# Cross-attention with routed experts: projections, values and merge split into smaller pieces, with a re-spaced step schedule around the single shared PSUM bank

A Trainium2 kernel in Tile, reviewed for correctness before it was run.

## The reference

~~~python
import numpy as np
import jax
import jax.numpy as jnp
def _softmax(x, axis=-1):
    return jax.nn.softmax(x, axis=axis)
def _gelu(x):
    return jax.nn.gelu(x, approximate=True)
def _silu(x):
    return jax.nn.silu(x)
def _sigmoid(x):
    return jax.nn.sigmoid(x)
def _layernorm(x, axis=-1, eps=1e-05):
    m = jnp.mean(x, axis=axis, keepdims=True)
    v = jnp.var(x, axis=axis, keepdims=True)
    return (x - m) / jnp.sqrt(v + eps)
def _scatter_add(tgt, idx, src, axis=0):
    return tgt.at[idx].add(src)
def _segment_sum(src, seg, n):
    return jax.ops.segment_sum(src, seg, n)
kernel_name = 'mk_flamingo_gated_d1_seqx_r4_651f52'
def setup_inputs(seed: int=0):
    np.random.seed(seed)
    _w = jnp.asarray
    def _rec_inputs():
        import jax
        import jax.numpy as jnp
        _rk = jax.random.key(seed)
        x = 7.22e-05 + 1 * jax.random.normal(jax.random.fold_in(_rk, 1), (8, 256, 512), jnp.float32)
        _lenS = 256 - jax.random.randint(jax.random.fold_in(_rk, 7), (8,), 0, max(1, 256 // 4) + 1, jnp.int32)
        _lenS2 = 256 - jax.random.randint(jax.random.fold_in(_rk, 8), (8,), 0, max(1, 256 // 4) + 1, jnp.int32)
        _ctx_2048P = jax.random.normal(jax.random.fold_in(_rk, 11), (8, 16, 512), jnp.float32)
        _ctx_2048c = jax.random.dirichlet(jax.random.fold_in(_rk, 511), 0.3 * jnp.ones((16,), jnp.float32), (8, 256))
        _ctx_2048t = jnp.einsum('bsk,bkd->bsd', _ctx_2048c, _ctx_2048P)
        _ctx_2048t = _ctx_2048t * jax.lax.rsqrt(jnp.mean(jnp.square(_ctx_2048t)) + 1e-12) * 0.953939
        ctx_2048 = 4.13588e-05 + 0.999923 * (_ctx_2048t + 0.3 * jax.random.normal(jax.random.fold_in(_rk, 611), (8, 256, 512), jnp.float32))
        _g = jax.random.normal(jax.random.fold_in(_rk, 9001), (2, 1), jnp.float32)
        _g = jnp.sign(_g) * jnp.maximum(jnp.abs(_g), 1.0) + (_g == 0) * 1.0
        g_xattn = _g[0]
        g_ffn = _g[1]
        return (x, ctx_2048, g_xattn, g_ffn)
    x, ctx_2048, g_xattn, g_ffn = _rec_inputs()
    def _L0_xattn_setup():
        import jax, jax.numpy as jnp
        import numpy as np
        B, D, N, H = (4, 256, 512, 16)
        HD = D // H
        def rotate_half(x):
            x1 = x[..., 0::2]
            x2 = x[..., 1::2]
            return jnp.stack((-x2, x1), axis=-1).reshape(x.shape)
        def apply_cached_rotary_emb(freqs, t):
            return t * freqs[0] + rotate_half(t) * freqs[1]
        key = jax.random.key(seed)
        ks = jax.random.split(key, 13)
        s = 1.0 / np.sqrt(D)
        inp = {'query': jax.random.normal(ks[0], (B, D, N), jnp.float32), 'key': jax.random.normal(ks[1], (B, D, N), jnp.float32), 'value': jax.random.normal(ks[2], (B, D, N), jnp.float32), 'encoding': jax.random.normal(ks[3], (2, 1, 1, N, HD), jnp.float32), 'Wq': jax.random.normal(ks[4], (D, D), jnp.float32) * s, 'bq': jax.random.normal(ks[5], (D,), jnp.float32) * s, 'Wk': jax.random.normal(ks[6], (D, D), jnp.float32) * s, 'bk': jax.random.normal(ks[7], (D,), jnp.float32) * s, 'Wv': jax.random.normal(ks[8], (D, D), jnp.float32) * s, 'bv': jax.random.normal(ks[9], (D,), jnp.float32) * s, 'Wm': jax.random.normal(ks[10], (D, D), jnp.float32) * s, 'bm': jax.random.normal(ks[11], (D,), jnp.float32) * s}
        return inp
    _L0_xattn_all = _L0_xattn_setup()
    _L0_xattn_in = {k: v for k, v in _L0_xattn_all.items() if k in ('encoding', 'Wq', 'bq', 'Wk', 'bk', 'Wv', 'bv', 'Wm', 'bm')}
    del _L0_xattn_all
    def _L0_ffn_setup():
        import jax, jax.numpy as jnp
        import numpy as np
        B, S, D, M, E, K = (4, 512, 512, 1024, 8, 2)
        def _routed_moe(x, gate_w, w0, w1, wo):
            T = x.shape[0]
            logits = jnp.einsum('td,de->te', x, gate_w)
            top_logits, top_idx = jax.lax.top_k(logits, K)
            top_w = jax.nn.softmax(top_logits, axis=-1)
            cw = jnp.zeros((T, E), dtype=x.dtype).at[jnp.arange(T)[:, None], top_idx].add(top_w)
            out = jnp.zeros_like(x)
            for e in range(E):
                h = jax.nn.silu(x @ w0[e]) * (x @ w1[e])
                out = out + cw[:, e:e + 1] * (h @ wo[e])
            return out
        key = jax.random.key(seed)
        ks = jax.random.split(key, 5)
        inputs = jax.random.normal(ks[0], (B, S, D), dtype=jnp.float32)
        gate_w = jax.random.normal(ks[1], (D, E), dtype=jnp.float32) * D ** (-0.5)
        w0 = jax.random.normal(ks[2], (E, D, M), dtype=jnp.float32) * D ** (-0.5)
        w1 = jax.random.normal(ks[3], (E, D, M), dtype=jnp.float32) * D ** (-0.5)
        wo = jax.random.normal(ks[4], (E, M, D), dtype=jnp.float32) * M ** (-0.5)
        decoder_segment_ids = jax.random.randint(jax.random.fold_in(key, 1), (B, S), 0, 2).astype(jnp.int32)
        decoder_positions = jnp.tile(jnp.arange(S, dtype=jnp.int32)[None, :], (B, 1))
        return {'inputs': inputs, 'gate_w': gate_w, 'w0': w0, 'w1': w1, 'wo': wo, 'decoder_segment_ids': decoder_segment_ids, 'decoder_positions': decoder_positions}
    _L0_ffn_all = _L0_ffn_setup()
    _L0_ffn_in = {k: v for k, v in _L0_ffn_all.items() if k in ('gate_w', 'w0', 'w1', 'wo', 'decoder_segment_ids', 'decoder_positions')}
    del _L0_ffn_all
    return {'x': x, 'ctx_2048': ctx_2048, 'g_xattn': g_xattn, 'g_ffn': g_ffn, 'L0_xattn_encoding': _L0_xattn_in['encoding'], 'L0_xattn_Wq': _L0_xattn_in['Wq'], 'L0_xattn_bq': _L0_xattn_in['bq'], 'L0_xattn_Wk': _L0_xattn_in['Wk'], 'L0_xattn_bk': _L0_xattn_in['bk'], 'L0_xattn_Wv': _L0_xattn_in['Wv'], 'L0_xattn_bv': _L0_xattn_in['bv'], 'L0_xattn_Wm': _L0_xattn_in['Wm'], 'L0_xattn_bm': _L0_xattn_in['bm'], 'L0_ffn_gate_w': _L0_ffn_in['gate_w'], 'L0_ffn_w0': _L0_ffn_in['w0'], 'L0_ffn_w1': _L0_ffn_in['w1'], 'L0_ffn_wo': _L0_ffn_in['wo'], 'L0_ffn_decoder_segment_ids': _L0_ffn_in['decoder_segment_ids'], 'L0_ffn_decoder_positions': _L0_ffn_in['decoder_positions']}
def reference(x, ctx_2048, g_xattn, g_ffn, L0_xattn_encoding, L0_xattn_Wq, L0_xattn_bq, L0_xattn_Wk, L0_xattn_bk, L0_xattn_Wv, L0_xattn_bv, L0_xattn_Wm, L0_xattn_bm, L0_ffn_gate_w, L0_ffn_w0, L0_ffn_w1, L0_ffn_wo, L0_ffn_decoder_segment_ids, L0_ffn_decoder_positions):
    import jax
    import jax.numpy as jnp
    def _L0_xattn_ref(query, key, value, encoding, Wq, bq, Wk, bk, Wv, bv, Wm, bm):
        import jax, jax.numpy as jnp
        import numpy as np
        B, D, N, H = (4, 256, 512, 16)
        HD = D // H
        def rotate_half(x):
            x1 = x[..., 0::2]
            x2 = x[..., 1::2]
            return jnp.stack((-x2, x1), axis=-1).reshape(x.shape)
        def apply_cached_rotary_emb(freqs, t):
            return t * freqs[0] + rotate_half(t) * freqs[1]
        b, d_model, n = query.shape
        def proj(W, bias, x):
            return jnp.einsum('oi,bin->bon', W, x) + bias[None, :, None]
        q = proj(Wq, bq, query).reshape(b, HD, H, n)
        k = proj(Wk, bk, key).reshape(b, HD, H, n)
        v = proj(Wv, bv, value).reshape(b, HD, H, n)
        q = jnp.transpose(apply_cached_rotary_emb(encoding, jnp.transpose(q, (0, 2, 3, 1))), (0, 3, 1, 2))
        k = jnp.transpose(apply_cached_rotary_emb(encoding, jnp.transpose(k, (0, 2, 3, 1))), (0, 3, 1, 2))
        scores = jnp.einsum('bdhn,bdhm->bhnm', q, k) / np.float32(np.sqrt(HD))
        prob = jax.nn.softmax(scores, axis=-1)
        x = jnp.einsum('bhnm,bdhm->bdhn', prob, v)
        out = jnp.einsum('oi,bin->bon', Wm, x.reshape(b, d_model, n)) + bm[None, :, None]
        return out
    def _L0_ffn_ref(inputs, gate_w, w0, w1, wo, decoder_segment_ids, decoder_positions):
        import jax, jax.numpy as jnp
        import numpy as np
        B, S, D, M, E, K = (4, 512, 512, 1024, 8, 2)
        def _routed_moe(x, gate_w, w0, w1, wo):
            T = x.shape[0]
            logits = jnp.einsum('td,de->te', x, gate_w)
            top_logits, top_idx = jax.lax.top_k(logits, K)
            top_w = jax.nn.softmax(top_logits, axis=-1)
            cw = jnp.zeros((T, E), dtype=x.dtype).at[jnp.arange(T)[:, None], top_idx].add(top_w)
            out = jnp.zeros_like(x)
            for e in range(E):
                h = jax.nn.silu(x @ w0[e]) * (x @ w1[e])
                out = out + cw[:, e:e + 1] * (h @ wo[e])
            return out
        b, s, d = inputs.shape
        x = inputs.reshape(b * s, d)
        out = _routed_moe(x, gate_w, w0, w1, wo)
        return out.reshape(b, s, d)
    x = x + jnp.tanh(g_xattn[0]) * _L0_xattn_ref(_layernorm(x, axis=-1), ctx_2048, ctx_2048, L0_xattn_encoding, L0_xattn_Wq, L0_xattn_bq, L0_xattn_Wk, L0_xattn_bk, L0_xattn_Wv, L0_xattn_bv, L0_xattn_Wm, L0_xattn_bm)
    x = x + jnp.tanh(g_ffn[0]) * _L0_ffn_ref(_layernorm(x, axis=-1), L0_ffn_gate_w, L0_ffn_w0, L0_ffn_w1, L0_ffn_wo, L0_ffn_decoder_segment_ids, L0_ffn_decoder_positions)
    return x
_drawn_inputs = setup_inputs
def setup_inputs(seed=0):
    import zlib
    import numpy as np
    out = dict(_drawn_inputs(seed))
    spreads = {}
    factors = {}
    for name, (base, spread) in spreads.items():
        noise = np.random.default_rng([zlib.crc32(name.encode()), seed]).standard_normal(out[name].shape)
        drawn = base * np.exp(spread * noise) if base else spread * noise
        out[name] = jnp.asarray(drawn.astype(out[name].dtype))
    for name, factor in factors.items():
        out[name] = (out[name] * factor).astype(out[name].dtype)
    return out
~~~

## The kernel before

This version passed the check below.

Parts that the change does not touch are left out, as marked.

~~~python
from contextlib import ExitStack
import concourse.bass as bass
import concourse.tile as tile
from concourse import mybir
from concourse.masks import make_identity
from concourse._compat import with_exitstack
FP = mybir.dt.float32
AF = mybir.ActivationFunctionType
ALU = mybir.AluOpType
AX = mybir.AxisListType
PSUM = bass.MemoryType.PSUM
P = 128
B, C, N = 8, 256, 512
H, HD = 16, 16
HG = P // HD
NG = H // HG
SLOT = 32
NS = P // SLOT
CC = C // P
NCH = N // P
UNITS = 2 * NG
E, M = 8, 1024
DC = N // P
MC = M // P
NT = B * CC
TOK = B * C
EPS = 1e-5
CAP = 544
HALF = CAP // 2
CT = CAP // P
AHEAD, EARLY, LATE = 6, 432, 160
CAPS = [EARLY + LATE] + [CAP] * (E - 1)
ROWS = -(-max(c + -(-(TOK - c) // P) * P for c in CAPS) // P) * P
ROW = N + 1 + E
NOBODY = 1 << 20
I32 = mybir.dt.int32
SGN, MASK, BQ, BQ2, BK, BK2, BM, GATES, REV, NCOLS = 0, 1, 9, 11, 13, 15, 17, 19, 21, 29
NOVER = -(-(TOK - CAP) // P)
# ... lines 39 to 58 left out
):
    nc = tc.nc
    const = ctx.enter_context(tc.tile_pool(name="const", bufs=1))
    keep = ctx.enter_context(tc.tile_pool(name="keep", bufs=1))
    xres = {}
    taken = keep.tile([P, E], FP, tag="taken", name="taken")
    all_tiles = [P, E, NOVER]
    there = keep.tile(all_tiles, FP, tag="there", name="there")
    lefts = keep.tile(all_tiles, FP, tag="lefts", name="lefts")
    starts = keep.tile(all_tiles, FP, tag="starts", name="starts")
    n_over = keep.tile([P, 1], FP, tag="n_over", name="n_over")
    n_over_i = keep.tile([P, 1], I32, tag="n_over_i", name="n_over_i")
    ident = const.tile([P, P], FP, tag="ident", name="ident")
    make_identity(nc, ident)
    neg_half = const.tile([P, CC], FP, tag="neg_half", name="neg_half")
    nc.gpsimd.memset(neg_half, -0.5)
    col = const.tile([P, NCOLS], FP, tag="col", name="col")
    tg = const.tile([P, 2], FP, tag="tg", name="tg")
    tbm = const.tile([P, CC], FP, tag="tbm", name="tbm")
    gw = const.tile([P, DC, E], FP, tag="gw", name="gw")
    rev_w = col[:, REV : REV + E].unsqueeze(1).to_broadcast([P, CC, E])
    def steps(name, n, first, step, down=0):
        whole = const.tile([P, n], I32, tag=f"{name}_i", name=f"{name}_i")
        nc.gpsimd.iota(whole, [[step, n]], base=first, channel_multiplier=down)
        t = const.tile([P, n], FP, tag=name, name=name)
# ... lines 84 to 86 left out
    over = const.tile([P, E, NOVER], FP, tag="over", name="over")
# ... lines 88 to 98 left out
    before = const.tile([P, P], FP, tag="before", name="before")
    nc.gpsimd.memset(before, 1.0)
    nc.gpsimd.affine_select(before, before, [[1, P]], ALU.is_gt, 0.0, base=0, channel_multiplier=-1)
    ones = const.tile([P, P], FP, tag="ones", name="ones")
    nc.gpsimd.memset(ones, 1.0)
    nc.gpsimd.memset(taken, 0.0)
    spare = const.tile([P, 2, NS], FP, tag="spare", name="spare")
# ... lines 106 to 116 left out
    spare_col = const.tile([P, 2], FP, tag="spare_col", name="spare_col")
    nc.vector.tensor_reduce(spare_col, spare, AX.X, ALU.add)
    half_col = const.tile([P, 2], FP, tag="half_col", name="half_col")
    dram = ctx.enter_context(tc.tile_pool(name="dram", bufs=1, space=bass.MemoryType.DRAM))
    rows = dram.tile([E * ROWS, ROW], FP, tag="rows", name="rows")
    out_rows = out.rearrange("b c n -> (b c) n")
    class Norm:
        def __init__(self, pool, part, srcs):
            self.srcs = srcs
            self.mv = pool.tile([P, CC, 2], FP, tag="mv" + part, name="mv")
            self.st = [pool.tile([P, 6], FP, tag=f"st{part}{c}", name="st") for c in range(CC)]
            self.rstd = pool.tile([P, CC], FP, tag="rstd" + part, name="rstd")
            self.less = pool.tile([P, CC], FP, tag="less" + part, name="less")
# ... lines 130 to 140 left out
    w_even = ctx.enter_context(tc.tile_pool(name="w_even", bufs=1))
    def load_matrix(pool, name, src, e):
        t = pool.tile([P, src.shape[1], src.shape[3]], FP, tag=name, name=name)
# ... lines 144 to 152 left out
    def wait_for(ins, others, reason):
        for other in others:
            tc.add_manual_dep(
# ... lines 156 to 163 left out
    class Rows:
        def __init__(self, pool, at, n_rows):
            self.n_rows, self.turned = n_rows, 0
            self.tiles = tiles_of(n_rows)
            self.xt = pool.tile([P, len(self.tiles), ROW], FP, tag="xt", name="xt")
            self.hT = pool.tile([P, DC, n_rows], FP, tag="hT", name="hT")
# ... lines 170 to 174 left out
            self.ids = [self.xt[:n, j, N : N + 1].bitcast(I32) for j, n in self.tiles]
        def turn(self, get, copy):
            if self.turned == len(self.tiles):
                return
# ... lines 179 to 181 left out
            for d in range(DC):
                nc.tensor.transpose(
                    pt[:, d * P : d * P + n], self.xt[:n, j, d * P : (d + 1) * P], ident[:n, :n]
                )
            copy(
                self.hT[:, :, j * P : j * P + n],
                pt.rearrange("p (d t) -> p d t", d=DC)[:, :, :n],
            )
        def turn_all(self, get, copy):
            while self.turned < len(self.tiles):
                self.turn(get, copy)
        def weights(self, e):
            return self.xt[:, :, N + 1 + e : N + 2 + e]
        def residuals(self, ys):
            self.ys = ys
            for y, at in zip(ys, self.ids):
                gather = nc.gpsimd.indirect_dma_start(
                    out=y[: at.shape[0], :],
                    out_offset=None,
                    in_=out_rows,
                    in_offset=bass.IndirectOffsetOnAxis(ap=at, axis=0),
                    bounds_check=TOK - 1,
                    oob_is_err=False,
                )
                wait_for(gather.ins, sent, "sums of the experts so far")
        def hidden(self, wg, wu, pool, sg_pool, blocks, get, later):
            self.act = pool.tile([P, MC, self.n_rows], FP, tag="act", name="act")
            step = self.n_rows // blocks
            for lo in range(0, self.n_rows, step):
                for mc in range(MC):
                    gu = get()
                    for ps, w in zip(gu, (wg, wu)):
                        for d in range(DC):
                            nc.tensor.matmul(
                                ps[:, :step],
                                lhsT=w[:, d, mc * P : (mc + 1) * P],
                                rhs=self.hT[:, d, lo : lo + step],
                                start=(d == 0),
                                stop=(d == DC - 1),
                            )
                            if ps is gu[1] and d == DC - 1:
                                later(self.gate, sg_pool, gu, mc, lo, step)
                            yield
        def gate(self, sg_pool, gu, mc, lo, step):
            sg = sg_pool.tile([P, step], FP, tag="sg", name="sg")
            nc.scalar.activation(sg, gu[0][:, :step], AF.Silu)
            nc.vector.tensor_tensor(
                self.act[:, mc, lo : lo + step], sg, gu[1][:, :step], ALU.mult
            )
        def project(self, wout, wt, get):
# ... lines 232 to 234 left out
            for j, n in self.tiles[-1:] + self.tiles[:-1]:
                po, y = get(), self.ys[j]
                parts = 1 if n > P // 2 else 2 if n > P // 4 else 4
                space, w = P // parts, N // parts
                for mc in range(MC):
                    for i in range(parts):
                        nc.tensor.matmul(
                            po[i * space : i * space + n, :w],
                            lhsT=self.act[:, mc, j * P : j * P + n],
                            rhs=wout[:, mc, i * w : (i + 1) * w],
                            start=(mc == 0),
                            stop=(mc == MC - 1),
                        )
                    if mc < MC - 1:
                        yield
                for i in range(parts):
# ... lines 251 to 270 left out
                yield
    def at_once(fn, *args):
        fn(*args)
    with ExitStack() as fill:
        att, prep, ps_att = ExitStack(), ExitStack(), ExitStack()
        xp = att.enter_context(tc.tile_pool(name="att_x", bufs=3))
        wp = att.enter_context(tc.tile_pool(name="att_w", bufs=1))
        p1 = att.enter_context(tc.tile_pool(name="att_1", bufs=1))
        p2 = att.enter_context(tc.tile_pool(name="att_2", bufs=2))
        p4 = att.enter_context(tc.tile_pool(name="att_4", bufs=4))
        r1 = prep.enter_context(tc.tile_pool(name="prep_1", bufs=1, side="right"))
        r2 = prep.enter_context(tc.tile_pool(name="prep_2", bufs=2, side="right"))
        r4 = prep.enter_context(tc.tile_pool(name="prep_4", bufs=4, side="right"))
        ps_s = fill.enter_context(tc.tile_pool(name="ps_s", bufs=3, space=PSUM, side="right"))
        ps_1 = ps_att.enter_context(tc.tile_pool(name="ps_1", bufs=1, space=PSUM))
        nobody = wp.tile([P, ROW], FP, tag="nobody", name="nobody")
        nc.gpsimd.memset(nobody, 0.0)
        nc.gpsimd.memset(nobody[:, N : N + 1].bitcast(I32), NOBODY)
        vones = [
            wp.tile([P, NCH, H, 2 * HD], FP, tag=f"vones{i}", name=f"vones{i}") for i in range(2)
        ]
        for t in vones:
            nc.gpsimd.memset(t[:, :, :, HD:], 1.0)
        nms = [wp.tile([P, NCH, P], FP, tag=f"nm{par}", name=f"nm{par}") for par in range(2)]
        for t in nms:
            nc.gpsimd.memset(t, 0.0)
        def clear(e):
            at, rest = e * ROWS, CAPS[e] - CT * P
            nc.sync.dma_start(
                out=rows[at : at + CT * P, :].rearrange("(r p) c -> p r c", p=P),
                in_=nobody.unsqueeze(1).to_broadcast([P, CT, ROW]),
            )
            nc.sync.dma_start(out=rows[at + CT * P : at + CAPS[e], :], in_=nobody[:rest, :])
        def load_x(b):
            for c in range(CC):
                t = xp.tile([P, N], FP, tag=f"x{c}", name=f"x{b}_{c}")
                nc.sync.dma_start(out=t, in_=x[b, c * P : (c + 1) * P, :])
                xres[b * CC + c] = t
        def load_ctx(b):
            t = r2.tile([P, CC, N], FP, tag="ctx", name=f"ctx{b}")
            nc.sync.dma_start(out=t, in_=kv[b].rearrange("(c p) n -> p c n", p=P))
            return t
        def weight(name, src, shape, pool=r1):
            t = pool.tile(shape, FP, tag=name, name=name)
            nc.sync.dma_start(out=t, in_=src)
            return t
        def square(name, src, pool=r1):
            return weight(name, src.rearrange("(c p) o -> p c o", p=P), [P, CC, C], pool)
        ctxs = {}
        ctxs[0] = load_ctx(0)
        wk_s = square("wk", wk)
        load_x(0)
        nc.sync.dma_start(out=col, in_=cols)
        wq_s = square("wq", wq)
        f = weight("f", enc.rearrange("f p n -> p f n"), [P, 2, N])
        wv_s = square("wv", wv)
        bv_s = weight("bv", bv.rearrange("(g p) -> p g", p=P), [P, CC])
        wm_s = square("wm", wm, wp)
        nc.sync.dma_start(out=gw, in_=gate_w.rearrange("(c p) e -> p c e", p=P))
        nc.scalar.activation(tg, col[:, GATES : GATES + 2], AF.Tanh)
        nc.vector.tensor_scalar(f[:, 1, :], f[:, 1, :], col[:, SGN : SGN + 1], None, ALU.mult)
        for par in range(2):
            nc.vector.tensor_reduce(
                half_col[:, par : par + 1], col[:, MASK + par : MASK + HG : 2], AX.X, ALU.add
            )
        nc.vector.tensor_scalar(half_col, half_col, float(HD**0.5), None, ALU.mult)
        def bank():
            return ps_1.tile([P, N], FP, tag="m", name="m")
        def constant_bias():
            ps = bank()
            for c in range(CC):
                for g in range(NG):
                    nc.tensor.matmul(
                        ps[:, c : c + 1],
                        lhsT=wm_s[:, g, c * P : (c + 1) * P],
# ... lines 346 to 348 left out
                    )
            nc.vector.tensor_tensor(tbm, ps[:, :CC], col[:, BM : BM + CC], ALU.add)
            nc.vector.tensor_scalar(tbm, tbm, tg[:, 0:1], None, ALU.mult)
        xns, straight, turned, qs, ks, keys = {}, {}, {}, {}, {}, {}
        qas, es, avs_, outs, ats, pays, logit = {}, {}, {}, {}, {}, {}, {}
        norms = {}
        def query_stats(b, c):
            if c == 0:
                norms[b] = Norm(p2, "q", [xres[b * CC + c2] for c2 in range(CC)])
            norms[b].stats(c)
        def query_norm(b):
            xns[b] = r1.tile([P, CC, N], FP, tag="xn", name=f"xn{b}")
            norms[b].scales()
            for c in range(CC):
                norms[b].apply(nc.gpsimd if b else nc.vector, xns[b][:, c, :], c)
        def loads(b):
            load_x(b)
            ctxs[b] = load_ctx(b)
        def turn(b, name, g):
            src, w, bias = (xns[b], wq_s, BQ) if name == "q" else (ctxs[b], wk_s, BK)
            ps = bank()
            for c in range(CC):
                nc.tensor.matmul(
                    ps,
                    lhsT=w[:, c, g * P : (g + 1) * P],
                    rhs=src[:, c, :],
                    start=(c == 0),
                    stop=(c == CC - 1),
                )
            t = r4.tile([P, N], FP, tag="straight", name="straight")
            nc.scalar.activation(t, ps, AF.Identity, bias=col[:, bias + g : bias + g + 1])
            swapped = r4.tile([P, N], FP, tag="swapped", name="swapped")
            for i in range(2):
                nc.sync.dma_start(out=swapped[i::2, :], in_=t[1 - i :: 2, :])
            straight[b, name, g], turned[b, name, g] = t, swapped
        def rotate(b, name, g):
            eng = nc.vector if (b, name, g) == (0, "k", 0) else nc.gpsimd
            t, swapped = straight.pop((b, name, g)), turned.pop((b, name, g))
            a = r1.tile([P, N], FP, tag=f"a{name}", name="a")
            eng.tensor_tensor(a, t, f[:, 0, :], ALU.mult)
            eng.tensor_tensor(swapped, swapped, f[:, 1, :], ALU.mult)
            if name == "q":
                qs[b, g] = p1.tile([P, N], FP, tag=f"q{g}", name="q")
                eng.tensor_tensor(qs[b, g], a, swapped, ALU.add)
                return
            eng.tensor_tensor(a, a, swapped, ALU.add)
            for par in range(2):
                t = p1.tile([P, N], FP, tag=f"k{g}{par}", name="k")
# ... lines 397 to 399 left out
                    half_col[:, par : par + 1],
                    spare_col[:, par : par + 1],
                    ALU.mult,
                    ALU.add,
                )
                ks[UNITS * b + 2 * g + par] = t
        def values(b, mp):
            ps = bank()
            for i in range(2):
                mc = 2 * mp + i
                for c in range(CC):
                    nc.tensor.matmul(
                        ps[:, i * C : (i + 1) * C],
                        lhsT=ctxs[b][:, c, mc * P : (mc + 1) * P],
                        rhs=wv_s[:, c, :],
                        start=(c == 0),
                        stop=(c == CC - 1),
                    )
            for i in range(2):
                nc.scalar.copy(
                    vones[b % 2][:, 2 * mp + i, :, :HD],
                    ps[:, i * C : (i + 1) * C].rearrange("p (h d) -> p h d", d=HD),
                )
        def slot(j):
            return slice(j * SLOT, (j + 1) * SLOT)
        def spare_of(u):
            return HD * (1 - u % 2)
        def scores(u, i, jp):
            q, k = qs[u // UNITS, u // 2 % 2], ks[u]
            nm = nms[u % 2]
            ps = ps_s.tile([P, 2, N], FP, tag="s", name="s")
            for j in range(2):
                sl = slot(2 * jp + j)
                nc.tensor.matmul(
                    ps[:, j, :],
                    lhsT=q[sl, i * P : (i + 1) * P],
# ... lines 436 to 438 left out
                )
            at = 2 * jp * SLOT + spare_of(u)
            nc.vector.tensor_reduce(
                nm[:, i, at : at + SLOT + 1 : SLOT], ps, AX.X, ALU.max, negate=True
            )
        def lower(u):
            nm = nms[u % 2]
            ps = bank()
            for i in range(NCH):
                nc.tensor.transpose(ps[:, i * P : (i + 1) * P], nm[:, i, :], ident)
            qa = p2.tile([P, N], FP, tag="qa", name="qa")
            nc.vector.tensor_tensor(qa, ps, qs[u // UNITS, u // 2 % 2], ALU.add)
            qas[u] = qa
        def exponentials(u, mc, jp):
            if (u, mc) not in es:
                es[u, mc] = p4.tile([P, NS, N], FP, tag="e", name="e")
            ps = ps_s.tile([P, 2, N], FP, tag="s", name="s")
            for j in range(2):
                sl = slot(2 * jp + j)
                nc.tensor.matmul(
                    ps[:, j, :],
                    lhsT=ks[u][sl, mc * P : (mc + 1) * P],
                    rhs=qas[u][sl, :],
                    start=True,
                    stop=True,
                )
            nc.scalar.activation(
                es[u, mc][:, 2 * jp : 2 * jp + 2, :], ps, AF.Exp, scale=float(HD**-0.5)
            )
        def attend(u, mc):
            b, g, par = u // UNITS, u // 2 % 2, u % 2
            if mc == 0:
                avs_[u] = ps_1.tile([P, N], FP, tag="av", name="av")
            e = es.pop((u, mc))
            for j in range(NS):
                nc.tensor.matmul(
                    avs_[u][slot(j), :],
                    lhsT=vones[b % 2][:, mc, g * HG + 2 * j + par, :],
                    rhs=e[:, j, :],
                    start=(mc == 0),
                    stop=(mc == NCH - 1),
                )
            if mc == NCH - 1:
                t = p1.tile([P, N], FP, tag="avs", name="avs")
                nc.scalar.copy(t, avs_[u])
                avs_[u] = t
        def normalise(u):
            b, g, par = u // UNITS, u // 2 % 2, u % 2
            t = avs_.pop(u)
            ps = bank()
            for i in range(NCH):
                nc.tensor.transpose(ps[:, i * P : (i + 1) * P], t[:, i * P : (i + 1) * P], ident)
            by = ps.rearrange("p (i j d) -> p i j d", i=NCH, d=SLOT)
            rec = p2.tile([P, NCH, NS], FP, tag="rec", name="rec")
            nc.vector.reciprocal(rec, by[:, :, :, HD])
            if par == 0:
                outs[b, g] = p2.tile([P, NCH, NS, 2, HD], FP, tag="o", name="o")
            nc.vector.tensor_tensor(
                outs[b, g][:, :, :, par, :],
                by[:, :, :, :HD],
                rec.unsqueeze(3).to_broadcast([P, NCH, NS, HD]),
                ALU.mult,
            )
        def turn_back(b, g):
            o = outs.pop((b, g))
            ps = bank()
            for i in range(NCH):
                nc.tensor.transpose(
                    ps[:, i * P : (i + 1) * P], o[:, i].rearrange("p j q d -> p (j q d)"), ident
                )
            ats[b, g] = p1.tile([P, N], FP, tag=f"at{g}", name="at")
            nc.scalar.copy(ats[b, g], ps)
        def merge(b, c):
            x_t = xres[b * CC + c]
            ps = bank()
            for g in range(NG):
                nc.tensor.matmul(
                    ps,
                    lhsT=wm_s[:, g, c * P : (c + 1) * P],
                    rhs=ats[b, g],
                    start=(g == 0),
                    stop=(g == NG - 1),
                )
            t = p2.tile([P, N], FP, tag="mrg", name="mrg")
            nc.scalar.activation(t, ps, AF.Identity, bias=tbm[:, c : c + 1], scale=tg[:, 0:1])
            (nc.vector if b == B - 1 else nc.gpsimd).tensor_tensor(x_t, x_t, t, ALU.add)
            nc.sync.dma_start(out=out[b, c * P : (c + 1) * P, :], in_=x_t)
        def token_stats(b, c):
            if c == 0:
                norms[b] = Norm(p2, "t", [xres.pop(b * CC + c2) for c2 in range(CC)])
            norms[b].stats(c)
            if c == CC - 1:
                norms[b].scales()
        def token_norm(b, c):
            if c == 0:
                pays[b] = p1.tile([P, CC, ROW], FP, tag="pay", name="pay")
            norms[b].apply(nc.vector, pays[b][:, c, :N], c)
        hTs = {}
        def token_turn(b, c):
            pt = bank()
            for d in range(DC):
                nc.tensor.transpose(
                    pt[:, d * P : (d + 1) * P], pays[b][:, c, d * P : (d + 1) * P], ident
                )
            hTs[c] = p2.tile([P, DC, P], FP, tag="hT", name="hT")
            nc.scalar.copy(hTs[c], pt.rearrange("p (d t) -> p d t", d=DC))
        def small(name, shape, dtype=FP):
            return p2.tile(shape, dtype, tag=name, name=name)
        def wide(a):
            return a.unsqueeze(2).to_broadcast([P, CC, E])
        def top(name, vals):
            m = small(f"m{name}", [P, CC])
# ... lines 551 to 553 left out
            nc.vector.tensor_tensor(eq, eq, rev_w, ALU.mult)
            at_ = small(f"at{name}", [P, CC])
            nc.vector.tensor_reduce(at_, eq, AX.X, ALU.max)
            hot = small(f"hot{name}", [P, CC, E])
            nc.vector.tensor_tensor(hot, rev_w, wide(at_), ALU.is_equal)
            return m, hot
        def choose(b):
            lg = bank()
            for c in range(CC):
                hT = hTs.pop(c)
                for d in range(DC):
                    nc.tensor.matmul(
                        lg[:, c * E : (c + 1) * E],
                        lhsT=hT[:, d, :],
# ... lines 568 to 573 left out
            logit[b] = (logits, *top("1", logits))
        def choose_second(b):
            logits, m1, hot1 = logit.pop(b)
            rest = small("rest", [P, CC, E])
            nc.vector.scalar_tensor_tensor(rest, hot1, -3.0e38, logits, ALU.mult, ALU.add)
            m2, hot2 = top("2", rest)
            r = small("r", [P, CC])
            nc.vector.tensor_tensor(r, m2, m1, ALU.subtract)
# ... lines 582 to 584 left out
            logit[b] = hot1, hot2, r, both
        def route(b):
            hot1, hot2, r, both = logit.pop(b)
            pay = pays.pop(b)
            cnt = bank()
            for c in range(CC + 1):
                for c2 in range(min(c + 1, CC)):
                    nc.tensor.matmul(
                        cnt[:, c * E : (c + 1) * E],
                        lhsT=before if c2 == c else ones,
                        rhs=both[:, c2, :],
                        start=(c2 == 0),
# ... lines 597 to 600 left out
            nc.vector.reciprocal(den, den)
            nc.vector.tensor_scalar(den, den, tg[:, 1:2], None, ALU.mult)
            nc.vector.tensor_tensor(r, r, den, ALU.mult)
            wts = small("wts", [P, CC, E])
# ... lines 605 to 613 left out
            logit[b] = hot1, hot2, pay, counts
        def send(b):
            hot1, hot2, pay, counts = logit.pop(b)
            place = small("place", [P, CC, E])
# ... lines 618 to 625 left out
            for k, hot in enumerate((hot1, hot2)):
                nc.vector.tensor_tensor(hot, hot, place, ALU.mult)
                at = small(f"at_{k}", [P, CC])
                nc.vector.tensor_reduce(at, hot, AX.X, ALU.add)
                at_i = small(f"at_i{k}", [P, CC], I32)
                nc.vector.tensor_copy(at_i, at)
                for c in range(CC):
                    ins = nc.gpsimd.indirect_dma_start(
# ... lines 634 to 642 left out
                    scatters.append(ins)
        beside = {}
        def do(step, place, fn, *args):
            beside.setdefault((step, place), []).append((fn, args))
        per_batch = UNITS * NCH
        LAG = NCH + 1
        for b in range(B):
            t = b * per_batch
            if b:
                do(t - 19, 1, loads, b)
                for c in range(CC):
                    do(t - 17, 1 + c, query_stats, b, c)
                do(t - 17, 2, query_norm, b)
                for i, (name, g) in zip((-12, -11, -4, -3), (("k", 0), ("q", 0), ("k", 1), ("q", 1))):
                    do(t + i, 2, turn, b, name, g)
                for i, (name, g) in zip((-4, -3, 4, 5), (("k", 0), ("q", 0), ("k", 1), ("q", 1))):
                    do(t + i, 2, rotate, b, name, g)
            for mp in range(2):
                do(t + mp + (0 if b else 2), 2, values, b, mp)
            for w in range(UNITS):
                u = UNITS * b + w
                s = t + w * NCH
                for mc in range(NCH):
                    do(s + LAG + 1 + mc, 1, attend, u, mc)
                do(s + NCH, 1, lower, u)
                if u + 1 < UNITS * B:
                    do(s + LAG + 5, 2, normalise, u)
                    if w % 2:
                        do(s + LAG + 6, 2, turn_back, b, w // 2)
            if b + 1 == B:
                break
            s = t + per_batch + LAG + 3
            do(s, 2, merge, b, 0)
            do(s + 1, 2, merge, b, 1)
            for c in range(CC):
                do(s + 2, 1 + c, token_stats, b, c)
                do(s + 3, 1 + c, token_norm, b, c)
                do(s + 5 + c, 1, token_turn, b, c)
            rest = (11, 2), (12, 1), (13, 1), (14, 1)
            if b + 2 == B:
                rest = (8, 2), (9, 1), (10, 1), (11, 1)
            for at, fn in zip(rest, (choose, choose_second, route, send)):
                do(s + at[0], at[1], fn, b)
        do(-4, 2, turn, 0, "k", 0)
        for c in range(CC):
            do(-4, 2, query_stats, 0, c)
        do(-4, 2, query_norm, 0)
        do(-4, 2, turn, 0, "q", 0)
        do(-3, 0, rotate, 0, "k", 0)
        do(-3, 0, rotate, 0, "q", 0)
        do(0, 2, turn, 0, "k", 1)
        do(1, 2, turn, 0, "q", 1)
        do(3, 2, rotate, 0, "k", 1)
        do(3, 2, rotate, 0, "q", 1)
        do(7, 2, constant_bias)
        for e in range(E):
            do(2 * e, 0, clear, e)
        do(2 * per_batch, 0, lambda: firsts.append(matrices(0, w_even)))
        n_steps = B * per_batch
        early = {}
        t = AHEAD * per_batch + per_batch + LAG + 3
        def start_early():
            prep.close()
            pool = fill.enter_context(tc.tile_pool(name="early", bufs=1, side="right"))
            early["pool"] = pool
            early["sg"] = fill.enter_context(tc.tile_pool(name="early_sg", bufs=2, side="right"))
            nc.vector.tensor_scalar(taken[:, 0:1], taken[:, 0:1], float(EARLY), None, ALU.max)
            early["rows"] = Rows(pool, 0, EARLY)
            early["y"] = [
                pool.tile([P, N], FP, tag=f"y{j}", name="y") for j, _ in early["rows"].tiles
            ]
            for y in early["y"]:
                nc.vector.memset(y, 0.0)
        do(t - 1, 1, start_early)
        for at in ((t + 4, 2), (t + 5, 2), (t + 7, 1), (t + 9, 2)):
            do(*at, lambda: early["rows"].turn(bank, nc.scalar.copy))
        held = []
        holding = [True]
        def later(fn, *args):
            held.append((fn, args))
            if not holding[0]:
                flush()
        def flush():
            while held:
                fn, args = held.pop(0)
                fn(*args)
        def pair():
            ps = ps_s.tile([P, 2, N], FP, tag="s", name="s")
            return ps[:, 0, :], ps[:, 1, :]
        def early_work():
            wg, wu, wout = firsts[0]
# ... lines 734 to 739 left out
        with tc.manual_schedule():
            for t in range(min(k[0] for k in beside), max(k[0] for k in beside) + 1):
                for place in range(3):
                    for fn, args in beside.pop((t, place), ()):
                        fn(*args)
                    if place == 2:
                        continue
                    t2 = t - LAG
                    if 0 <= t2 < n_steps:
                        if t < n_steps:
# ... lines 750 to 756 left out
            work = early_work()
            go(1)
            normalise(UNITS * B - 1)
            go(2)
            turn_back(b, NG - 1)
            go(1)
            merge(b, 0)
            go(1)
            merge(b, 1)
            for c in range(CC):
                token_stats(b, c)
            for c in range(CC):
                token_norm(b, c)
            go(7)
            token_turn(b, 0)
            go(1)
            token_turn(b, 1)
            go(1)
            choose(b)
            choose_second(b)
            go(4)
            route(b)
            send(b)
            holding[0] = False
            flush()
            att.close()
            ps_att.close()
            w_odd = ctx.enter_context(tc.tile_pool(name="w_odd", bufs=1, reuse_waits="tile"))
# ... lines 785 to 791 left out
        loop_p = ctx.enter_context(tc.tile_pool(name="loop", bufs=1))
        ps_x = ctx.enter_context(tc.tile_pool(name="ps_x", bufs=2, space=PSUM))
        def get_x():
            return ps_x.tile([P, N], FP, tag="pt", name="pt")
        n_over_v = nc.values_load(n_over_i[0:1, 0:1], min_val=0, max_val=E * NOVER)
        with tc.For_i(0, n_over_v, 1):
            rank = loop_p.tile(all_tiles, FP, tag="rank", name="rank")
            nc.vector.tensor_tensor(rank, there, ahead.rearrange("p (e k) -> p e k", e=E), ALU.mult)
            best = loop_p.tile([P, 1], FP, tag="best", name="best")
# ... lines 801 to 803 left out
            def pick(name, values):
                picked = loop_p.tile(all_tiles, FP, tag="picked", name="picked")
                nc.vector.tensor_tensor(picked, rank, values, ALU.mult)
                t = loop_p.tile([P, 1], FP, tag=name, name=name)
                nc.vector.tensor_reduce(t, picked, AX.XY, ALU.add)
                return t
            n_left = pick("n_left", lefts)
            where = loop_p.tile([P, 2], I32, tag="where", name="where")
# ... lines 812 to 817 left out
            hot = loop_p.tile([P, E], FP, tag="hot", name="hot")
# ... lines 819 to 822 left out
            wt = loop_p.tile([P, 1, 1], FP, tag="wt", name="wt")
            nc.vector.tensor_tensor(hot, hot, r.xt[:, 0, N + 1 :], ALU.mult)
            nc.vector.tensor_reduce(wt, hot.unsqueeze(1), AX.X, ALU.add)
            valid = loop_p.tile([P, 1], FP, tag="valid", name="valid")
            nc.vector.tensor_tensor(valid, row, n_left, ALU.is_lt)
            number_f = loop_p.tile([P, 1], FP, tag="number_f", name="number_f")
# ... lines 829 to 834 left out
            r.ids = [loop_p.tile([P, 1], I32, tag="number_i", name="number_i")]
            nc.vector.tensor_copy(r.ids[0], number_f)
            y = loop_p.tile([P, N], FP, tag="y", name="y")
# ... lines 838 to 844 left out
        late_p = ctx.enter_context(tc.tile_pool(name="late", bufs=1, reuse_waits="tile"))
        fx = ctx.enter_context(tc.tile_pool(name="fx", bufs=2, reuse_waits="tile"))
# ... lines 847 to 854 left out
    actp = ctx.enter_context(tc.tile_pool(name="act", bufs=1))
    sgp = ctx.enter_context(tc.tile_pool(name="sg", bufs=3))
    yp = ctx.enter_context(tc.tile_pool(name="y", bufs=1))
    y_all = [yp.tile([P, N], FP, tag=f"y{i}", name=f"y{i}") for i in range(2 * (CT + 1))]
    for y in y_all:
        tc.keep_in_program_order(nc.vector.memset(y, 0.0))
    ps_gu = ctx.enter_context(tc.tile_pool(name="ps_gu", bufs=2, space=PSUM, side="right"))
    ps_o = ctx.enter_context(tc.tile_pool(name="ps_o", bufs=2, space=PSUM, side="right"))
    def some_ys(n):
        ys = [y_all.pop(0) for _ in range(n)]
        y_all.extend(ys)
        return ys
    def expert(ws_e, r, wt, blocks, after):
        wg, wu, wout = ws_e
        r.residuals(some_ys(len(r.tiles)))
        def gu():
            return [ps_gu.tile([P, N], FP, tag=name, name=name) for name in ("g", "u")]
# ... lines 872 to 874 left out
        for _ in r.project(wout, wt, lambda: ps_o.tile([P, N], FP, tag="po", name="po")):
            if after and len(sent) != n:
                n = len(sent)
                after.turn(get_x, nc.vector.tensor_copy)
        if after:
            after.turn_all(get_x, nc.vector.tensor_copy)
# ... lines 881 to 887 left out
def kernel(**inputs):
# ... lines 889 to 891 left out
    get = {k: np.asarray(v) for k, v in inputs.items()}
    pair = np.arange(HD) ^ 1
    def by_head(a):
        a = np.swapaxes(a.reshape(*a.shape[:-1], HD, H), -1, -2)
        return a.reshape(*a.shape[:-2], C), a[..., pair].reshape(*a.shape[:-2], C)
    wq, wq2 = by_head(get["L0_xattn_Wq"].T)
    wk, wk2 = by_head(get["L0_xattn_Wk"].T)
# ... lines 899 to 902 left out
    bk, bk2 = by_head(get["L0_xattn_bk"])
    enc = get["L0_xattn_encoding"].reshape(2, N, HD).transpose(0, 2, 1)
    cols = np.zeros((P, NCOLS), np.float32)
    cols[:, SGN] = np.where(np.arange(P) % 2 == 0, -1.0, 1.0)
    cols[np.arange(P), MASK + np.arange(P) // HD] = HD**-0.5
    for at, v in ((BQ, bq), (BQ2, bq2), (BK, bk), (BK2, bk2)):
        cols[:, at : at + NG] = v.reshape(NG, P).T
    cols[:, BM : BM + CC] = get["L0_xattn_bm"].reshape(CC, P).T
    cols[:, GATES] = get["g_xattn"][0]
    cols[:, GATES + 1] = get["g_ffn"][0]
    cols[:, REV : REV + E] = np.arange(E, 0, -1)
    arrays = {
        "x": get["x"],
# ... lines 916 to 922 left out
        "enc": np.tile(enc, (1, HG, 1)),
        "bv": bv,
        "cols": cols,
        "gate_w": get["L0_ffn_gate_w"],
        "w0": get["L0_ffn_w0"],
# ... lines 928 to 932 left out
    for name, a in arrays.items():
        a = np.ascontiguousarray(a)
        sent[f"in_{name}"] = a
        args.append(
            nc.dram_tensor(
# ... lines 938 to 940 left out
    args.append(nc.dram_tensor("out_x", (B, C, N), FP, kind="ExternalOutput").ap())
    with tile.TileContext(nc) as tc:
        gated_cross_attention_moe(tc, *args)
    r = run_bass_kernel_spmd(nc, [sent], core_ids=[0])
    return r.results[0]["out_x"]
~~~

## The change

Nearly all side work of the attention phase goes through one PSUM bank, so a long matmul group plus its evacuation holds up the score and exponential stream. The change cuts the query/key projections and the output merge into two column halves, and the value projection into one chunk per call. Each piece gets its own step, except that batch 0's value chunks go two to a step. Normalise and turn-back move one place earlier, and the routing steps are spread out, so that each use of the bank is short and adjacent uses overlap less.

~~~diff
--- before.py
+++ after.py
@@ -363,25 +363,30 @@
                 norms[b].apply(nc.gpsimd if b else nc.vector, xns[b][:, c, :], c)
         def loads(b):
             load_x(b)
             ctxs[b] = load_ctx(b)
-        def turn(b, name, g):
+        def turn(b, name, g, cols):
             src, w, bias = (xns[b], wq_s, BQ) if name == "q" else (ctxs[b], wk_s, BK)
-            ps = bank()
+            ps = bank()[:, cols]
             for c in range(CC):
                 nc.tensor.matmul(
                     ps,
                     lhsT=w[:, c, g * P : (g + 1) * P],
-                    rhs=src[:, c, :],
+                    rhs=src[:, c, cols],
                     start=(c == 0),
                     stop=(c == CC - 1),
                 )
-            t = r4.tile([P, N], FP, tag="straight", name="straight")
-            nc.scalar.activation(t, ps, AF.Identity, bias=col[:, bias + g : bias + g + 1])
+            if cols.start == 0:
+                t = r4.tile([P, N], FP, tag="straight", name="straight")
+                straight[b, name, g] = t
+            t = straight[b, name, g]
+            nc.scalar.activation(t[:, cols], ps, AF.Identity, bias=col[:, bias + g : bias + g + 1])
+            if cols.stop < N:
+                return
             swapped = r4.tile([P, N], FP, tag="swapped", name="swapped")
             for i in range(2):
                 nc.sync.dma_start(out=swapped[i::2, :], in_=t[1 - i :: 2, :])
-            straight[b, name, g], turned[b, name, g] = t, swapped
+            turned[b, name, g] = swapped
         def rotate(b, name, g):
             eng = nc.vector if (b, name, g) == (0, "k", 0) else nc.gpsimd
             t, swapped = straight.pop((b, name, g)), turned.pop((b, name, g))
             a = r1.tile([P, N], FP, tag=f"a{name}", name="a")
@@ -402,25 +407,21 @@
                     ALU.mult,
                     ALU.add,
                 )
                 ks[UNITS * b + 2 * g + par] = t
-        def values(b, mp):
-            ps = bank()
-            for i in range(2):
-                mc = 2 * mp + i
-                for c in range(CC):
-                    nc.tensor.matmul(
-                        ps[:, i * C : (i + 1) * C],
-                        lhsT=ctxs[b][:, c, mc * P : (mc + 1) * P],
-                        rhs=wv_s[:, c, :],
-                        start=(c == 0),
-                        stop=(c == CC - 1),
-                    )
-            for i in range(2):
-                nc.scalar.copy(
-                    vones[b % 2][:, 2 * mp + i, :, :HD],
-                    ps[:, i * C : (i + 1) * C].rearrange("p (h d) -> p h d", d=HD),
-                )
+        def values(b, mc):
+            ps = bank()[:, :C]
+            for c in range(CC):
+                nc.tensor.matmul(
+                    ps,
+                    lhsT=ctxs[b][:, c, mc * P : (mc + 1) * P],
+                    rhs=wv_s[:, c, :],
+                    start=(c == 0),
+                    stop=(c == CC - 1),
+                )
+            nc.scalar.copy(
+                vones[b % 2][:, mc, :, :HD], ps.rearrange("p (h d) -> p h d", d=HD)
+            )
         def slot(j):
             return slice(j * SLOT, (j + 1) * SLOT)
         def spare_of(u):
             return HD * (1 - u % 2)
@@ -507,21 +508,28 @@
                     ps[:, i * P : (i + 1) * P], o[:, i].rearrange("p j q d -> p (j q d)"), ident
                 )
             ats[b, g] = p1.tile([P, N], FP, tag=f"at{g}", name="at")
             nc.scalar.copy(ats[b, g], ps)
-        def merge(b, c):
+        merged = {}
+        def merge(b, c, cols):
             x_t = xres[b * CC + c]
-            ps = bank()
+            ps = bank()[:, cols]
             for g in range(NG):
                 nc.tensor.matmul(
                     ps,
                     lhsT=wm_s[:, g, c * P : (c + 1) * P],
-                    rhs=ats[b, g],
+                    rhs=ats[b, g][:, cols],
                     start=(g == 0),
                     stop=(g == NG - 1),
                 )
-            t = p2.tile([P, N], FP, tag="mrg", name="mrg")
-            nc.scalar.activation(t, ps, AF.Identity, bias=tbm[:, c : c + 1], scale=tg[:, 0:1])
+            if cols.start == 0:
+                merged[c] = p2.tile([P, N], FP, tag="mrg", name="mrg")
+            t = merged[c]
+            nc.scalar.activation(
+                t[:, cols], ps, AF.Identity, bias=tbm[:, c : c + 1], scale=tg[:, 0:1]
+            )
+            if cols.stop < N:
+                return
             (nc.vector if b == B - 1 else nc.gpsimd).tensor_tensor(x_t, x_t, t, ALU.add)
             nc.sync.dma_start(out=out[b, c * P : (c + 1) * P, :], in_=x_t)
         def token_stats(b, c):
             if c == 0:
@@ -645,57 +653,64 @@
         def do(step, place, fn, *args):
             beside.setdefault((step, place), []).append((fn, args))
         per_batch = UNITS * NCH
         LAG = NCH + 1
+        whole = slice(0, N)
+        halves = slice(0, N // 2), slice(N // 2, N)
+        group_turns = ("k", 0), ("q", 0), ("k", 1), ("q", 1)
         for b in range(B):
             t = b * per_batch
             if b:
                 do(t - 19, 1, loads, b)
                 for c in range(CC):
                     do(t - 17, 1 + c, query_stats, b, c)
                 do(t - 17, 2, query_norm, b)
-                for i, (name, g) in zip((-12, -11, -4, -3), (("k", 0), ("q", 0), ("k", 1), ("q", 1))):
-                    do(t + i, 2, turn, b, name, g)
-                for i, (name, g) in zip((-4, -3, 4, 5), (("k", 0), ("q", 0), ("k", 1), ("q", 1))):
-                    do(t + i, 2, rotate, b, name, g)
-            for mp in range(2):
-                do(t + mp + (0 if b else 2), 2, values, b, mp)
+                first = (-12, -10, -4, -2) if b == 1 else (-14, -12, -4, -2)
+                for i, name_g in zip(first, group_turns):
+                    for h, cols in enumerate(halves):
+                        do(t + i + h, 2, turn, b, *name_g, cols)
+                for i, name_g in zip((-4, -3, 4, 5), group_turns):
+                    do(t + i, 2, rotate, b, *name_g)
+            at = (2, 2, 3, 3) if b == 0 else (-8, -7, 0, 1) if b == 1 else (-10, -9, 0, 1)
+            for mc, i in enumerate(at):
+                do(t + i, 2, values, b, mc)
             for w in range(UNITS):
                 u = UNITS * b + w
                 s = t + w * NCH
                 for mc in range(NCH):
                     do(s + LAG + 1 + mc, 1, attend, u, mc)
                 do(s + NCH, 1, lower, u)
                 if u + 1 < UNITS * B:
-                    do(s + LAG + 5, 2, normalise, u)
+                    do(s + LAG + 5, 1, normalise, u)
                     if w % 2:
-                        do(s + LAG + 6, 2, turn_back, b, w // 2)
+                        do(s + LAG + 6, 1, turn_back, b, w // 2)
             if b + 1 == B:
                 break
             s = t + per_batch + LAG + 3
-            do(s, 2, merge, b, 0)
-            do(s + 1, 2, merge, b, 1)
             for c in range(CC):
-                do(s + 2, 1 + c, token_stats, b, c)
-                do(s + 3, 1 + c, token_norm, b, c)
-                do(s + 5 + c, 1, token_turn, b, c)
-            rest = (11, 2), (12, 1), (13, 1), (14, 1)
+                for h, cols in enumerate(halves):
+                    do(s + 2 * c + h, 2, merge, b, c, cols)
+                do(s + 4, 1 + c, token_stats, b, c)
+                do(s + 5, 1 + c, token_norm, b, c)
+            rest = (9, 1), (11, 1), (13, 1), (14, 1), (17, 1), (18, 1)
             if b + 2 == B:
-                rest = (8, 2), (9, 1), (10, 1), (11, 1)
-            for at, fn in zip(rest, (choose, choose_second, route, send)):
+                rest = (6, 2), (7, 2), (8, 2), (9, 1), (10, 2), (11, 1)
+            for c in range(CC):
+                do(s + rest[c][0], rest[c][1], token_turn, b, c)
+            for at, fn in zip(rest[CC:], (choose, choose_second, route, send)):
                 do(s + at[0], at[1], fn, b)
-        do(-4, 2, turn, 0, "k", 0)
+        do(-4, 2, turn, 0, "k", 0, whole)
         for c in range(CC):
             do(-4, 2, query_stats, 0, c)
         do(-4, 2, query_norm, 0)
-        do(-4, 2, turn, 0, "q", 0)
+        do(-4, 2, turn, 0, "q", 0, whole)
         do(-3, 0, rotate, 0, "k", 0)
         do(-3, 0, rotate, 0, "q", 0)
-        do(0, 2, turn, 0, "k", 1)
-        do(1, 2, turn, 0, "q", 1)
+        do(0, 2, turn, 0, "k", 1, whole)
+        do(1, 2, turn, 0, "q", 1, whole)
         do(3, 2, rotate, 0, "k", 1)
         do(3, 2, rotate, 0, "q", 1)
-        do(7, 2, constant_bias)
+        do(10, 2, constant_bias)
         for e in range(E):
             do(2 * e, 0, clear, e)
         do(2 * per_batch, 0, lambda: firsts.append(matrices(0, w_even)))
         n_steps = B * per_batch
@@ -713,9 +728,9 @@
             ]
             for y in early["y"]:
                 nc.vector.memset(y, 0.0)
         do(t - 1, 1, start_early)
-        for at in ((t + 4, 2), (t + 5, 2), (t + 7, 1), (t + 9, 2)):
+        for at in ((t + 4, 2), (t + 5, 2), (t + 9, 2), (t + 11, 2)):
             do(*at, lambda: early["rows"].turn(bank, nc.scalar.copy))
         held = []
         holding = [True]
         def later(fn, *args):
@@ -759,11 +774,11 @@
             normalise(UNITS * B - 1)
             go(2)
             turn_back(b, NG - 1)
             go(1)
-            merge(b, 0)
+            merge(b, 0, whole)
             go(1)
-            merge(b, 1)
+            merge(b, 1, whole)
             for c in range(CC):
                 token_stats(b, c)
             for c in range(CC):
                 token_norm(b, c)
~~~

## The check

The check is the build for the chip, then a run in the instruction-level simulator with its race detector on. The run must end, and the outputs must be finite and agree with the reference within bounds. The ways it can end:

A. it passes
B. a data race: two accesses to the same memory (SBUF, PSUM or DRAM) that nothing orders, a PSUM bank conflict among them
C. a semaphore race: a wait that different increments can meet, or an increment or clear that is not ordered with a wait and can change what the wait sees
D. deadlock or hang: instructions wait on each other for ever, whether the build finds the cycle, the simulator stops, or the run times out
E. NaN or inf turns up in an output or on the way
F. wrong values: finite, but they differ from the reference by more than the check allows
G. a read of memory that was never written or still holds another tile's data, or an access out of bounds
H. the build refuses the kernel: no space, an operand or instruction that the hardware rules do not allow, or a check of the builder such as low-precision accumulation
I. the chip stops the program with an error

## The review, before the run

**Shared bank.** `ps_1` has `bufs=1`, and each call still takes one tile tagged `m`. `bank()[:, cols]` stays within 512 fp32 columns. A `start=True` in the second half clears written-bits for the whole bank (the Trainium skill's PSUM page). The first half was a different, already evacuated tile, so nothing is lost. PSUM remains 6 + 1 + 1 = 8 banks.

**Halves.** `cols.start == 0` creates the tile and `cols.stop < N` returns early. The swap DMAs and the residual add therefore run only after both halves. `whole` satisfies the first condition and not the second, so it creates the tile and does not return early. Both halves write disjoint columns of `straight` and `mrg`.

**`straight`/`swapped`, 4 slots.** With t = 16b, projections start at t-14, -12, -4, -2 and rotations run at t-4, -3, +4, +5. The next batch's k0 at t+2 reuses the slot freed at t-4, and its q0 at t+4 the one freed at t-3. Safe. Second halves at -13, -11, -3, -1 all precede their rotations.

**`xn`, 1 slot.** The last read is now step t-1, place 2, the same cell as `query_norm(b+1)`. The reader was appended by an earlier `b`, so it runs first.

**`vones[b % 2]`.** The last `attend` of batch b-2 is at t-11. The earliest `values` is at t-10. Chunks 2 and 3 at t and t+1 precede `attend` at t+8 and t+9. For b = 0, steps 2 and 3 precede step 6.

**`ctx`, 2 slots.** The load at t-19 reuses a tile last read at t-31.

**`x`, 3 slots.** `loads(b+3)` falls at t+29, place 1. `token_norm(b, 1)` now reads the old tile at t+29, place 2, later in program order. The sync queue waits for the vector engine. No vector work before that point needs a DMA queued behind those loads: the next swap DMAs come later in place 2, and scores at t+29 use keys rotated by t+21. So there is no cycle. The passing version already held such a forward wait: `query_norm(1)` at -1 against the projection of q1 at step 1.

**`pay`, 1 slot.** `send(b-1)` is at s+2 and `token_norm(b)` at s+5. For b = 6 the shorter list still runs norm 5, turns 6 and 7, choose 8, second 9, route 10, send 11.

**`at{g}`, `hT`, `o`, `avs`.** Merge reads end at t+27, and `at0` is rewritten at t+31. `choose` frees `hT` long before the next batch. `normalise` follows the last `attend` by one step.

**Names.** The loop variable `cols` shadows the DRAM argument, but `in_=cols` was already traced. `b` is still 7 in the tail.

**Least trusted: `start_early`.** It stays at step 119, while `send(5)` moves from 118 to 122 (s = 104, plus 18). The early 432 rows of expert 0 now hold batches 0–4, not 0–5.

- Ordering holds. `route(5)` at 121 and `send(5)` follow the `max(taken, 432)`, so batch 5 lands at row 432 or later, outside the early load. `send(4)` at 106 precedes the load. Unused early rows were cleared to `NOBODY`.
- Capacity: about 64 rows per batch, so three late batches bring about 192 against `LATE = 160`. Expert 0 likely overflows 592 rows by some 32. The `For_i(0, n_over_v, 1)` fallback then runs a trip, and `ROWS` = 2176 leaves room.
- That trip reads rows never cleared, which are NaN in the simulator. NaN stays in its own token's row through matmuls, and `valid` exists to mask such ids. The masking lines are not shown, so this closes only by design. The cost should be speed, not correctness.

**Early transposes.** Steps 124, 125, 129 and 131 cover all four tiles (432 rows) before `early_work` starts. The prep pools' last use is step 117, before `prep.close()`.

**Numerics.** Each output element keeps the same contraction order.

Chances: A 76%, B 3%, C 1%, D 5%, E 5%, F 5%, G 3%, H 1%, I 1%.

Forecast: A

## The result

The version produced NaN or inf.

~~~text
NonfiniteError: rows_131 has 46369 nan elements, 69.53125%
~~~

## The repair

A later version passed the same check. Against the failing version:

~~~diff
--- before.py
+++ after.py
@@ -686,18 +686,20 @@
             if b + 1 == B:
                 break
             s = t + per_batch + LAG + 3
             for c in range(CC):
                 for h, cols in enumerate(halves):
                     do(s + 2 * c + h, 2, merge, b, c, cols)
                 do(s + 4, 1 + c, token_stats, b, c)
                 do(s + 5, 1 + c, token_norm, b, c)
             rest = (9, 1), (11, 1), (13, 1), (14, 1), (17, 1), (18, 1)
+            if b + 1 == AHEAD:
+                rest = (9, 1), (10, 2), (11, 2), (12, 1), (13, 2), (14, 1)
             if b + 2 == B:
                 rest = (6, 2), (7, 2), (8, 2), (9, 1), (10, 2), (11, 1)
             for c in range(CC):
                 do(s + rest[c][0], rest[c][1], token_turn, b, c)
             for at, fn in zip(rest[CC:], (choose, choose_second, route, send)):
                 do(s + at[0], at[1], fn, b)
         do(-4, 2, turn, 0, "k", 0, whole)
         for c in range(CC):
             do(-4, 2, query_stats, 0, c)
~~~

## Why

**What the number says.** `ROW` is 512 + 1 + 8 = 521, and 128 × 521 = 66688. The tool's 46369 is 89 × 521, and 89/128 is 69.53125 %. So the reported access covered 128 whole rows of `rows`, with 39 written and 89 never written. The simulator fills unwritten memory with NaN.

**Which read.** `clear(e)` writes `CAPS[e]` rows: 592 for expert 0 (512 + 80) and 544 for the others. A 128-row read can meet unwritten rows only past that limit. Past it lies the overflow loop `with tc.For_i(0, n_over_v, 1):`, which takes one 128-row tile (`r.xt[:, 0, N + 1 :]`). It ran for an expert with 39 rows in that tile, which is 39 over its cap if the tile was that expert's first.

**Which expert.** The change moves the routing steps but does not alter what they compute. An overflow of any other expert would have been there in the passing version too. Only expert 0's placement depends on the schedule, through `start_early`:

`nc.vector.tensor_scalar(taken[:, 0:1], taken[:, 0:1], float(EARLY), None, ALU.max)`

This lifts expert 0's fill count to 432. Every batch sent afterwards must fit in the 160 `LATE` rows.

**The order of events.** `per_batch` is 16, `LAG` is 5 and `AHEAD` is 6, so `start_early` runs at step 119, place 1. For b = 5, s = 80 + 16 + 5 + 3 = 104.

- Before: `route` at 117 and `send` at 118. Batches 0–5 come before the lift, and batches 6 and 7 fill the late rows. About 128 rows are expected against 160.
- After: `rest` ends in `(17, 1), (18, 1)`, so `route` is at 121 and `send` at 122. Batches 0–4, about 320 rows, are lifted to 432, which wastes about 112 places. Batches 5–7 go late, about 192 rows against 160.

With 39 rows over the cap, the late batches brought 160 + 39 = 199. That is close to the expected 768 × 2 / 8 = 192. `n_over` becomes nonzero, a trip runs, and its load reads 39 sent rows and 89 unwritten ones.

**The repair.** For `b + 1 == AHEAD`, which is b = 5, it uses `(13, 2), (14, 1)` for `route` and `send`: steps 117 and 118. These two entries put batch 5 back before the lift. Of the other four entries the first turn stays at `(9, 1)`; the second turn and both choices move earlier so that their order still holds. The halved projections, the merge and the single-chunk `values` stay as they were, so they had no part in the fault.

This cures what the change broke, because the early rows again hold six batches. It does not make the overflow loop safe in the simulator. An input that pushes an expert past its cap by anything but a whole number of 128-row tiles would still read uncleared rows (not run). Clearing one more tile of 128 rows past each cap would give an expert's first overflow trip written rows to load (not run).

**Not settled.** The lines that compute `place`, update `taken` and issue the loop's load are left out. That expert 0 is the one, and that one trip ran, is arithmetic and not a printed value. Whether the output itself would have held NaN is also open, since the message names `rows_131` only.

## On a chip

On a chip the 89 rows would hold whatever bytes DRAM had. `valid` (`ALU.is_lt` against `n_left`) appears meant to discard those rows, so the intended cost is an extra overflow trip and not a wrong result. The tokens are separate in the matmuls, but `Rows.turn` transposes them against `ident` across the token rows; if the loop uses it, whether bytes that read as NaN stay in their own row there is not shown, so a wrong result is not ruled out. This rests on the code, whose masking lines are partly left out, and no chip run is shown.

## The review in hindsight

The review found the cause and chose another letter. Under `start_early` it wrote that `send(5)` moves to 122, that about 192 rows meet `LATE = 160`, that expert 0 "likely overflows 592 rows by some 32", and that the trip "reads rows never cleared, which are NaN in the simulator". The run showed 39 rows over.

The step that failed was "The cost should be speed, not correctness." It assumed, without checking, that a NaN masked later is harmless. The simulator reports NaN at the read itself, and the message names `rows_131`, not an output.

The shown code also argued against a quiet mask. `nc.vector.tensor_tensor(hot, hot, r.xt[:, 0, N + 1 :], ALU.mult)` multiplies the weight columns, those of the unwritten rows included, by a selector, and zero times NaN is NaN. The gate and projection matmuls would carry NaN on for at least those tokens.

There was a second sign. The passing version had room, about 128 rows against 160, so its pass was no evidence that an overflow trip survives this simulator. The review admitted that the point "closes only by design" and still gave E 5 %.

## What to carry to other kernels

When a schedule is re-spaced, look for steps that freeze a count or a split, such as a floor on a fill pointer, and recount which producers now come before and after them. Ordering can stay legal while the capacities behind it no longer fit.

Then follow any fallback path that wakes up, and check that every row it loads has been written. A mask applied later does not stop a simulator that reports NaN at the read.
